# A change to a kernel

A Trainium2 kernel in raw Bass. Each change is traced through the code before it is run; then its result is given, and at the end why.

## The inputs

The reference program's inputs, by name, type and shape:

~~~text
L0_attn_x: float32 [4, 1024, 256]
L0_attn_W_in: float32 [1024, 256]
L0_attn_conv_w: float32 [512, 1, 3]
L0_attn_conv_b: float32 [512]
L0_attn_W_xproj: float32 [96, 512]
L0_attn_W_dt: float32 [512, 64]
L0_attn_b_dt: float32 [512]
L0_attn_A_log: float32 [16]
L0_attn_D: float32 [512]
L0_attn_W_out: float32 [256, 512]
L0_ffn_router_w: float32 [8, 256]
L0_ffn_router_b: float32 [8]
L0_ffn_expert_w: float32 [8, 256, 256]
L0_ffn_expert_b: float32 [8, 256]
L1_attn_wq: float32 [256, 1024]
L1_attn_wk: float32 [256, 1024]
L1_attn_wv: float32 [256, 1024]
L1_attn_wo: float32 [1024, 256]
L1_attn_proj: float32 [64, 64]
L1_attn_w1: float32 [256, 1024]
L1_attn_b1: float32 [1024]
L1_attn_w2: float32 [1024, 256]
L1_attn_b2: float32 [256]
L1_attn_g1: float32 [256]
L1_attn_beta1: float32 [256]
L1_attn_g2: float32 [256]
L1_attn_beta2: float32 [256]
L1_ffn_wqkv: float32 [2, 256, 1536]
L1_ffn_q_scale: float32 [2, 64]
L1_ffn_k_scale: float32 [2, 64]
L1_ffn_wo: float32 [2, 512, 256]
L1_ffn_ln_g: float32 [2, 256]
L1_ffn_ln_b: float32 [2, 256]
L1_ffn_w1: float32 [2, 256, 1364]
L1_ffn_b1: float32 [2, 1364]
L1_ffn_w2: float32 [2, 682, 256]
L1_ffn_b2: float32 [2, 256]
~~~

## The kernel

This version passes the check below. Parts that the changes do not touch are left out, as marked.

~~~python
import concourse.bass as bass
from concourse import mybir
from contextlib import ExitStack
import numpy as np
FP32 = mybir.dt.float32
BF16 = mybir.dt.bfloat16
ALU = mybir.AluOpType
ACT = mybir.ActivationFunctionType
AX = mybir.AxisListType
P = 128
B, L, D = 4, 1024, 256
T = B * L
KD = D // P
BLK = 512
TB = BLK // P
NBLK = T // BLK
NT = T // P
LP = L + 1
EPS = 1e-5
HID, NS, RANK = 512, 16, 64
CT = HID // P
E = 8
H1, DH = 16, 64
FF1 = 1024
H2 = 8
INNER = H2 * DH
HID2 = int(D * 4 * 2 / 3)
MASKED = -1e30
class Turn:
    def __init__(self, pair, side):
        self.pair, self.side = pair, side
        self.i = pair * 2 + side
    def next(self):
        return Turn(self.pair, 1) if self.side == 0 else Turn(self.pair + 1, 0)
    def before(self):
        return Turn(self.pair, 0) if self.side else Turn(self.pair - 1, 1)
# ... lines 37 to 40 left out
    def __init__(self, sem, per=1, credit=0):
        self.sem, self.per, self.credit = sem, per, credit * per
    def at(self, i, k=None):
        return i * self.per + (self.credit + (self.per if k is None else k))
class Transfers:
    def __init__(self, sems, per=1, credit=0):
        self.sems, self.per, self.credit = sems, 16 * per, 16 * per * credit
    def at(self, turn, back=0):
        return turn.pair * self.per + (self.credit + self.per * (1 - back))
    def total(self, pairs):
        return self.credit + self.per * pairs
def give_credit(eng, *counts):
    for c in counts:
        for sem in (c.sems if isinstance(c, Transfers) else [c.sem]):
            eng.sem_inc(sem, c.credit)
class Scope:
    def __init__(self, nc, ctx, tag):
        self.nc, self.ctx, self.tag, self.sems = nc, ctx, tag, []
# ... lines 59 to 64 left out
    def sb(self, name, shape, dt=FP32):
        return self.ctx.enter_context(self.nc.sbuf_tensor(f"{self.tag}_{name}", shape, dt))
    def ps(self, name, shape, dt=FP32):
        return self.ctx.enter_context(self.nc.psum_tensor(f"{self.tag}_{name}", shape, dt))
    def sem(self, name):
        self.sems.append(self.nc.alloc_semaphore(f"{self.tag}_{name}"))
        return self.sems[-1]
    def counter(self, name, per=1, credit=0):
        return Counter(self.sem(name), per, credit)
    def transfer(self, name, per=1, credit=0):
        return Transfers([self.sem(f"{name}{s}") for s in range(2)], per, credit)
# ... lines 76 to 78 left out
        self.loaded, self.total = nc.alloc_semaphore(f"{tag}_loaded"), 0
    def sb(self, name, shape, dt=FP32):
        return self.memory.enter_context(self.nc.sbuf_tensor(f"{self.tag}_{name}", shape, dt))
def tiles_of(rows):
    return rows.rearrange("(t p) d -> p t d", p=P)
def block_rows(stream, turn, shift=0):
# ... lines 85 to 89 left out
        last = nc.vector.bn_stats(sums[:, t, :], x[:, t, :])
# ... lines 91 to 94 left out
        last = nc.vector.bn_aggr(mv[:, t, :], sums[:, t, :])
# ... lines 96 to 103 left out
        last = nc.vector.tensor_scalar(out[:, t, :], x[:, t, :], mv[:, t, 0:1], rstd[:, t:t + 1],
                                       ALU.subtract, ALU.mult)
# ... lines 106 to 109 left out
def state_space_stage(nc, tag, w, src, dst, ident):
# ... lines 111 to 114 left out
    SLOTS = 3
# ... lines 116 to 139 left out
        state = s.sb("state", [P, 2, CT, BLK])
# ... lines 141 to 150 left out
        x_in, after_in = [s.sem(f"x_in{k}") for k in range(SLOTS)], s.sem("after_in")
# ... lines 152 to 157 left out
        tp_ready, hT_ready = s.counter("tp_ready", per=KD), s.counter("hT_ready", per=KD)
# ... lines 159 to 173 left out
        state_ready = s.counter("state_ready", per=CT, credit=2)
# ... lines 175 to 182 left out
        pairs = [low, high]
        FIRST, END = -20, NS * N + 11
        def rows(stream, k):
            return stream[k * BLK:(k + 1) * BLK, :]
# ... lines 187 to 192 left out
            def load(k):
                sp.wait_ge(out_ready.sem, out_ready.at(k - SLOTS))
                sp.dma_start(x[:, k % SLOTS, :, :], tiles_of(rows(src, k))).then_inc(x_in[k % SLOTS], 16)
# ... lines 196 to 755 left out
class MoeWeights(Weights):
    def __init__(self, nc, memory, tag, w):
        super().__init__(nc, memory, tag)
        self.w, self.total = w, 16 * 4
# ... lines 760 to 764 left out
        self.rank = self.sb("rank", [P, E])
    def load(self, sp):
        w = self.w
        sp.dma_start(self.router[:, :, :], w["router"].rearrange("(k p) n -> p k n", p=P)).then_inc(self.loaded, 16)
        sp.dma_start(self.router_b[:, :], w["router_b"].partition_broadcast(P)).then_inc(self.loaded, 16)
        sp.dma_start(self.rank[:, :], w["rank"].partition_broadcast(P)).then_inc(self.loaded, 16)
        sp.dma_start(self.expert_b[:, :], w["expert_b"]).then_inc(self.loaded, 16)
        sp.dma_start(self.experts[:, :, :], w["experts"].rearrange("(k p) n -> p k n", p=P)).then_inc(self.experts_in, 16)
def moe_stage(nc, tag, own, src, dst, ident, upcoming):
    with ExitStack() as ctx:
# ... lines 775 to 777 left out
        experts, router, router_b, expert_b, rank = own.experts, own.router, own.router_b, own.expert_b, own.rank
# ... lines 779 to 784 left out
        best, total, key_max = s.sb("best", [P, TB]), s.sb("total", [P, TB]), s.sb("key_max", [P, TB])
# ... lines 786 to 796 left out
        x_in = s.transfer("x_in")
        sums_ready, mv_ready = s.counter("sums_ready", per=2), s.counter("mv_ready")
        eps_added, rstd_ready, n_ready = s.counter("eps_added"), s.counter("rstd_ready"), s.counter("n_ready")
        tp_ready, hT_ready = s.counter("tp_ready"), s.counter("hT_ready", credit=1)
# ... lines 801 to 807 left out
        y_out = s.transfer("y_out", credit=1)
        block = ctx.enter_context(nc.Block())
        @block.sync
        def _(sp):
            def load(turn):
                sp.dma_start(x[:, turn.side, :, :], flat_rows(src, turn)).then_inc(x_in.sems[turn.side], 16)
# ... lines 814 to 859 left out
        def _(dve):
# ... lines 861 to 906 left out
            def gate_columns(turn):
                dve.wait_ge(gateT_made.sem, gateT_made.at(turn.i))
                nc.vector.tensor_copy(gateT[0:E, turn.side, :], small[0:E, :]).then_inc(gateT_ready.sem, 1)
# ... lines 910 to 920 left out
            dve.wait_ge(own.loaded, own.total)
# ... lines 922 to 927 left out
        def _(pe):
            def transposes(turn):
                pe.wait_ge(n_ready.sem, n_ready.at(turn.i))
                pe.wait_ge(hT_ready.sem, hT_ready.at(turn.i - 1))
# ... lines 932 to 935 left out
            def route(turn):
                pe.wait_ge(hT_ready.sem, hT_ready.at(turn.i))
# ... lines 938 to 948 left out
            def tile(turn, t):
# ... lines 950 to 957 left out
                for pair in range(PAIRS):
                    if t:
                        pe.wait_ge(sum_ready.sem, sum_ready.at(turn.i, (t - 1) * E + 2 * pair + 2))
                    else:
                        pe.wait_ge(sum_ready.sem, sum_ready.at(turn.i - 1, (TB - 1) * E + 2 * pair + 2))
# ... lines 963 to 978 left out
            pe.wait_ge(own.loaded, own.total)
# ... lines 980 to 982 left out
            pe.wait_ge(own.experts_in, 16)
            turns(pe, NBLK, body)
# ... lines 985 to 997 stand in the diff
            sp.dma_start(self.wT[:, j, :, :], w[name].rearrange("(r p) d -> p r d", p=P)).then_inc(self.loaded, 16)
        for j in range(2):
            sp.dma_start(self.proj[j * DH:(j + 1) * DH, :], w["proj"]).then_inc(self.loaded, 16)
# ... lines 1001 to 1034 stand in the diff
        pc = [s.ps(f"pc{k}", [P, 512]) for k in range(3)]
        pt = s.ps("pt", [P, 512])
        score_banks = [pb[0], pb[1], pc[0], pc[1]]
# ... lines 1038 to 1045 stand in the diff
        tp_ready, hT_ready = s.counter("tp_ready"), s.counter("hT_ready", credit=1)
        proj_ready, exp_ready = s.counter("proj_ready", per=6), s.counter("exp_ready", per=4)
        min_ready, phi_ready = s.counter("min_ready", per=4), s.counter("phi_ready", per=4, credit=1)
# ... lines 1049 to 1061 stand in the diff
                at = turn.i * P
# ... lines 1063 to 1089 stand in the diff
            for side in range(2):
                sp.wait_ge(y_out.sems[side], y_out.total(NT // 2))
        @block.gpsimd
        def _(pool):
# ... lines 1094 to 1100 stand in the diff
                i = turn.i
                pool.wait_ge(mv_ready.sem, mv_ready.at(i))
                nc.gpsimd.tensor_tensor(rstd[:, :], mv[:, :, 1], eps[:, :], ALU.add).then_inc(eps_added.sem, 1)
# ... lines 1104 to 1106 left out
                nc.gpsimd.tensor_tensor(rstd2[:, :], mv[:, :, 1], rstd[:, :], ALU.mult).then_inc(eps_added.sem, 1)
                pool.wait_ge(eps_added.sem, eps_added.at(i, 2))
                nc.gpsimd.tensor_tensor(rstd2[:, :], rstd2[:, :], rstd[:, :], ALU.mult).then_inc(eps_added.sem, 1)
                pool.wait_ge(eps_added.sem, eps_added.at(i, 3))
# ... lines 1111 to 1126 stand in the diff
                nc.scalar.activation(wqk[:, j, k, g * 512:(g + 1) * 512], pa[f % 2][:, :], ACT.Copy).then_inc(folded_read.sem, 1)
            def grow(turn):
                for g in range(4):
                    act.wait_ge(proj_ready.sem, proj_ready.at(turn.i, g + 1))
                    act.wait_ge(phi_ready.sem, phi_ready.at(turn.i if g >= 2 else turn.i - 1, g - 1 if g >= 2 else g + 3))
                    nc.scalar.activation(grown[:, g % 2, :], pa[g % 2][:, :], ACT.Exp).then_inc(exp_ready.sem, 1)
            def values(turn, g):
                act.wait_ge(proj_ready.sem, proj_ready.at(turn.i, 5 + g))
                heads = H1 // 2
                nc.scalar.activation(v[:, turn.side, g * heads:(g + 1) * heads, 0:DH],
                                                pa[g][:, :].rearrange("p (h d) -> p h d", d=DH), ACT.Copy).then_inc(v_ready.sem, 1)
            def body(turn, before, more, more2):
# ... lines 1139 to 1158 stand in the diff
            values(Turn(0, 0), 0)
            values(Turn(0, 0), 1)
# ... lines 1161 to 1167 stand in the diff
            def front(turn):
                dve.wait_ge(rstd_ready.sem, rstd_ready.at(turn.i))
                nc.vector.tensor_scalar(h[:, turn.side, :], x[:, turn.side, 0, :], mv[:, 0, 0:1],
                                                   rstd[:, 0:1], ALU.subtract, ALU.mult).then_inc(h_ready.sem, 1)
                dve.wait_ge(h_ready.sem, h_ready.at(turn.i))
                dve.wait_ge(rstd2_ready.sem, rstd2_ready.at(turn.i))
                nc.vector.tensor_scalar(n[:, :], h[:, turn.side, :], rstd2[:, 0:1], None, ALU.mult).then_inc(n_ready.sem, 1)
            def hidden(turn):
                dve.wait_ge(tp_ready.sem, tp_ready.at(turn.i))
                for k in range(KD):
                    last = nc.vector.tensor_scalar(hT[:, k, :], pt[:, k * P:(k + 1) * P], gain[:, k:k + 1],
                                                   offset[:, k:k + 1], ALU.mult, ALU.add)
                last.then_inc(hT_ready.sem, 1)
            def features(turn):
                for g in range(4):
                    dve.wait_ge(exp_ready.sem, exp_ready.at(turn.i, g + 1))
                    nc.vector.tensor_scalar(grown[:, g % 2, :], grown[:, g % 2, :], 1.0, None, ALU.min).then_inc(min_ready.sem, 1)
                    dve.wait_ge(min_ready.sem, min_ready.at(turn.i, g + 1))
                    nc.vector.scalar_tensor_tensor(
# ... lines 1187 to 1192 stand in the diff
                dve.wait_ge(y_out.sems[turn.side], y_out.at(turn, back=1))
                nc.vector.tensor_tensor(y[:, turn.side, :], h_keep[:, :], pt[:, 0:D], ALU.add).then_inc(y_ready.sem, 1)
            def body(turn, before, more, more2):
                i = turn.i
                if before:
                    residual(turn.before())
                if more:
                    hidden(turn.next())
                for g in (2, 3, 0, 1):
                    dve.wait_ge(st_ready.sem, st_ready.at(i, (g + 2) % 4 + 1))
                    nc.vector.tensor_tensor(
# ... lines 1204 to 1234 stand in the diff
            dve.wait_ge(own.loaded, own.total)
            dve.wait_ge(zeroed.sem, zeroed.at(0))
            for j in range(2):
                half = slice(j * DH, (j + 1) * DH)
                last = nc.vector.tensor_copy(proj2[half, half], own.proj[half, :])
            last.then_inc(proj_laid.sem, 1)
            dve.wait_ge(consts.sem, consts.at(0))
            statistics(Turn(0, 0))
# ... lines 1243 to 1248 stand in the diff
            residual(Turn(NT // 2 - 1, 1))
        @block.tensor
        def _(pe):
            pe.wait_ge(own.loaded, own.total)
# ... lines 1253 to 1262 left out
            def transposes(turn):
                pe.wait_ge(n_ready.sem, n_ready.at(turn.i))
                pe.wait_ge(hT_ready.sem, hT_ready.at(turn.i - 1))
                pe.wait_ge(y_ready.sem, y_ready.at(turn.i - 2))
# ... lines 1267 to 1269 left out
            def queries_keys(turn):
                pe.wait_ge(hT_ready.sem, hT_ready.at(turn.i))
                for g in range(4):
                    if g < 2:
                        pe.wait_ge(v_ready.sem, v_ready.at(turn.i - 1, g + 1))
                    else:
                        pe.wait_ge(phi_ready.sem, phi_ready.at(turn.i, g - 1))
                    for r in range(GP):
                        cols = slice((g % 2 * GP + r) * P, (g % 2 * GP + r + 1) * P)
# ... lines 1279 to 1282 left out
            def values(turn, g):
                pe.wait_ge(phi_ready.sem, phi_ready.at(turn.i, 3 + g))
# ... lines 1285 to 1288 left out
            def scores_of(turn, g):
                i, side = turn.i, turn.side
                for j in range(2):
# ... lines 1292 to 1298 stand in the diff
                        ins = nc.tensor.matmul(score_banks[2 * g + j][:, a * P:(a + 1) * P],
                                               qkT[half, side, 1, g * GP + a, :],
                                               qkT[half, side, 0, g * GP + a, :], start=True, stop=True)
                        if a == GP - 1:
                            ins.then_inc(st_ready.sem, 1)
            def body(turn, before, more, more2):
# ... lines 1305 to 1356 stand in the diff
            transposes(Turn(0, 0))
            queries_keys(Turn(0, 0))
# ... lines 1359 to 1361 left out
class FfnWeights(Weights):
# ... lines 1363 to 1365 left out
        self.total = 16 * 6
# ... lines 1367 to 1372 left out
    def load(self, sp):
        w = self.w
        sp.dma_start(self.w1[:, :, :], w["w1"].rearrange("(k p) n -> p k n", p=P)).then_inc(self.loaded, 16)
        sp.dma_start(self.w2[:, :, :], w["w2"].rearrange("(m p) n -> p m n", p=P)).then_inc(self.loaded, 16)
        sp.dma_start(self.b1[:, :, :], w["b1"].rearrange("p (g m) -> p g m", m=self.b1.shape[2])).then_inc(self.loaded, 16)
        sp.dma_start(self.b2[:, :], w["b2"].partition_broadcast(P)).then_inc(self.loaded, 16)
        for v, to in ((w["gain"], self.gain), (w["offset"], self.offset)):
            sp.dma_start(to[:, :], v.rearrange("(k p) -> p k", p=P),
                         allow_slow_non_contiguous=True).then_inc(self.loaded, 16)
def ffn_stage(nc, tag, glu, own, src, shift_src, add_src, out_flat, out_padded, norm_out, ident, upcoming):
# ... lines 1383 to 1386 left out
    with ExitStack() as ctx:
# ... lines 1388 to 1393 left out
        add = s.sb("add", [P, 2, TB, D]) if add_src is not None else None
# ... lines 1395 to 1408 left out
        x_in = s.transfer("x_in", per=1 + 2 * shift_src + (add_src is not None))
# ... lines 1410 to 1413 left out
        hT_ready = s.counter("hT_ready", credit=1)
# ... lines 1415 to 1419 left out
        y_ready = s.counter("y_ready", per=TB, credit=2)
        y_out = s.transfer("y_out", per=(out_flat is not None) + (out_padded is not None and not norm_out), credit=1)
# ... lines 1422 to 1429 left out
        def _(sp):
            def load(turn):
                if shift_src:
                    sp.dma_start(xs[:, turn.side, :, 0:D // 2], block_rows(src, turn)[:, :, 0:D // 2]).then_inc(x_in.sems[turn.side], 16)
                    sp.dma_start(xs[:, turn.side, :, D // 2:D],
                                         block_rows(src, turn, 1)[:, :, D // 2:D]).then_inc(x_in.sems[turn.side], 16)
                    sp.dma_start(x[:, turn.side, :, :], block_rows(src, turn)).then_inc(x_in.sems[turn.side], 16)
                else:
                    sp.dma_start(x[:, turn.side, :, :], flat_rows(src, turn)).then_inc(x_in.sems[turn.side], 16)
                if add_src is not None:
                    sp.dma_start(add[:, turn.side, :, :], flat_rows(add_src, turn)).then_inc(x_in.sems[turn.side], 16)
# ... lines 1441 to 1467 left out
        def _(pool):
# ... lines 1469 to 1475 left out
            def body(turn, more):
# ... lines 1477 to 1481 left out
                first = nc.gpsimd.tensor_tensor(res[:, :, :], x[:, turn.side, :, :], b2_all, ALU.add)
# ... lines 1483 to 1496 left out
        def _(act_eng):
# ... lines 1498 to 1500 left out
            def body(turn, more):
                for m, width in enumerate(widths):
                    if glu:
# ... lines 1504 to 1509 left out
                        bank = up[2 * (m % 2) + (width == P)]
# ... lines 1511 to 1585 left out
        def _(pe):
# ... lines 1587 to 1594 left out
            def body(turn, more):
                pe.wait_ge(hT_ready.sem, hT_ready.at(turn.i))
                for m, width in enumerate(widths):
# ... lines 1598 to 1602 left out
                    for g in range(1 + (glu and width == P)):
                        bank = up[2 * (m % 2) + g] if glu else up[m % 4]
# ... lines 1605 to 1628 left out
class WindowConstants(Weights):
    def __init__(self, nc, memory, tag, w):
        super().__init__(nc, memory, tag)
        self.w, self.total = w, 16
        self.masks = self.sb("masks", [P, 3, 2 * P])
    def load(self, sp):
        w = self.w
        sp.dma_start(self.masks[:, :, :], w["masks"].rearrange("p (a n) -> p a n", n=2 * P)).then_inc(self.loaded, 16)
class WindowWeights(Weights):
    def __init__(self, nc, memory, tag, w, shared, first):
        super().__init__(nc, memory, tag)
        self.w, self.total, self.shared, self.first = w, 16 * 8, shared, first
# ... lines 1641 to 1643 left out
    def load(self, sp):
        w = self.w
        if self.first:
            self.shared.load(sp)
        sp.dma_start(self.wqkv[:, :, :], w["wqkv"].rearrange("(k p) n -> p k n", p=P)).then_inc(self.loaded, 16)
        sp.dma_start(self.wo[:, :, :], w["wo"].rearrange("(r p) n -> p r n", p=P)).then_inc(self.loaded, 16)
        for at, vec in ((0, "q_scale"), (1, "k_scale")):
            sp.dma_start(self.scales[:, at * DH:(at + 1) * DH], w[vec].partition_broadcast(P)).then_inc(self.loaded, 16)
            for j in range(2):
                to = (2 + at) * DH + j * (DH // 2)
                sp.dma_start(self.scales[:, to:to + DH // 2],
                             w[vec][(1 - j) * (DH // 2):(2 - j) * (DH // 2)].partition_broadcast(P))\
                  .then_inc(self.loaded, 16)
def window_attention_stage(nc, tag, own, src, dst, ident, upcoming):
    PR = H2 // 2
    with ExitStack() as ctx:
# ... lines 1660 to 1662 left out
        masks = own.shared.masks
# ... lines 1664 to 1677 left out
        den, rden = s.sb("den", [P, H2]), s.sb("rden", [P, H2])
        probsT = s.sb("probsT", [P, H2, 2, P])
        wide, rden_rows = s.sb("wide", [P, INNER]), s.sb("rden_rows", [P, PR, P])
# ... lines 1681 to 1688 left out
        x_in, res_in = s.transfer("x_in", per=3), s.transfer("res_in")
        table_ready = s.counter("table_ready")
        tp_ready, hT_ready = s.counter("tp_ready"), s.counter("hT_ready", credit=1)
# ... lines 1692 to 1703 left out
        ot_made, rden_ready, oT_ready = s.counter("ot_made"), s.counter("rden_ready"), s.counter("oT_ready", credit=1)
        wide_ready = s.counter("wide_ready")
        spread_made, rows_ready = s.counter("spread_made"), s.counter("rows_ready", credit=1)
        out_ready, y_ready = s.counter("out_ready"), s.counter("y_ready", credit=3)
        y_out = s.transfer("y_out", credit=1)
# ... lines 1709 to 1714 left out
            def load(turn):
                at = row(turn)
                return [(xs[:, turn.side, 0:D // 2], src[bass.ds(at + 1, P), 0:D // 2]),
                        (xs[:, turn.side, D // 2:D], src[bass.ds(at, P), D // 2:D]),
                        (raw[:, turn.side, :], own.w["tables"][bass.ds(turn.i * P, P), :])]
# ... lines 1720 to 1777 left out
        def _(act):
# ... lines 1779 to 1833 left out
            first = Turn(0, 0)
# ... lines 1835 to 1842 left out
        def _(dve):
            give_credit(dve, ss_steps, rot_ready, oT_ready, y_ready, y_out)
            dve.wait_ge(consts.sem, consts.at(0))
            def rotate(turn, j):
# ... lines 1847 to 1849 left out
                half = DH // 2
                def of_table(at, width):
                    return table[:, turn.side, at:at + width].unsqueeze(1).to_broadcast([P, H2, width])
                def heads(a):
# ... lines 1854 to 1929 left out
            first = Turn(0, 0)
# ... lines 1931 to 1940 left out
        def _(pe):
# ... lines 1942 to 1952 left out
            def project(turn, g):
                bank = pa[g % 2]
# ... lines 1955 to 1967 left out
            def scores(turn, g):
# ... lines 1969 to 1977 left out
                for r in range(2):
                    for j in range(2):
                        half = slice(j * DH, (j + 1) * DH)
# ... lines 1981 to 2063 left out
            first = Turn(0, 0)
# ... lines 2065 to 2072 left out
def rotary_tables():
    f = np.float32
    half = np.arange(0, DH, 2, dtype=f)
    inv = (f(1.0) / np.power(f(10000.0), half / f(DH))).astype(f)
    t = np.arange(L, dtype=f)
    freqs = t[:, None] * inv[None, :]
    base = (half + f(0.4 * DH)) / f(1.4 * DH)
    power = (t - f(L // 2)) / f(64.0)
    scale = np.power(base[None, :], power[:, None]).astype(f)
    cos, sin = np.cos(freqs).astype(f), np.sin(freqs).astype(f)
    parts = [cos * scale * f(8), cos / scale, sin * scale * f(8), sin / scale]
    full = [np.concatenate([-a if n >= 2 else a, a], axis=1) for n, a in enumerate(parts)]
    return np.tile(np.concatenate(full, axis=1).astype(f), (B, 1))
def window_masks():
    t, j = np.arange(P)[:, None], np.arange(P)[None, :]
    own, before = np.where(j <= t, 0.0, MASKED), np.where(j >= t, 0.0, MASKED)
    none = np.full((P, P), MASKED)
    return np.concatenate([own, none, own, before, before, own], axis=1).astype(np.float32)
# ... lines 2091 to 2102 left out
def program(nc, a, out):
    def scratch(name, rows):
        return nc.dram_tensor(name, (rows, D), FP32).ap()
# ... lines 2106 to 2108 left out
    with nc.sbuf_tensor("ident", [P, P], FP32) as ident_sb, ExitStack() as memory:
        with nc.semaphore("ident_in") as ident_in, nc.Block() as block:
            @block.sync
            def _(sp):
                sp.dma_start(ident_sb[:, :], a["ident"]).then_inc(ident_in, 16)
                sp.wait_ge(ident_in, 16)
        ident = ident_sb[:, :]
# ... lines 2116 to 2119 left out
        mlp = {k: a["L1_attn_" + v] for k, v in dict(w1="w1", b1="b1", w2="w2", b2="b2", gain="g2", offset="beta2").items()}
        mlp = FfnWeights(nc, memory, "mlp_w", False, mlp)
        shared = WindowConstants(nc, memory, "win_c", {"masks": a["masks"]})
        win = [WindowWeights(nc, memory, f"win{layer}_w",
                             dict({k: a["L1_ffn_" + k][layer] for k in ("wqkv", "wo", "q_scale", "k_scale")},
                                  tables=a["tables"]), shared, layer == 0) for layer in range(2)]
        glu = [FfnWeights(nc, memory, f"glu{layer}_w", True, {k: a["L1_ffn_" + v][layer] for k, v in dict(
            w1="w1", b1="b1", w2="w2", b2="b2", gain="ln_g", offset="ln_b").items()}) for layer in range(2)]
# ... lines 2128 to 2134 stand in the diff
                    experts=a["L0_ffn_expert_w"], expert_b=a["L0_ffn_expert_b"]))
                moe_stage(nc, "moe", moe, x1, x2, ident, lin)
            linear_attention_stage(nc, "lin", lin, x2, xa, ident, mlp)
        ffn_stage(nc, "mlp", False, mlp, xa, False, x2, x3, h3, True, ident, win[0])
        window_attention_stage(nc, "win0", win[0], h3, a0, ident, glu[0])
        ffn_stage(nc, "glu0", True, glu[0], a0, True, None, None, f0, False, ident, win[1])
        window_attention_stage(nc, "win1", win[1], f0, a1, ident, glu[1])
        ffn_stage(nc, "glu1", True, glu[1], a1, True, x3, out, None, False, ident, None)
        nc.clear_and_free_semaphores([shared.loaded])
# ... lines 2144 to 2157 left out
def laid_out(inputs):
    a = {k: np.asarray(v) for k, v in inputs.items()}
    a["L0_attn_x"] = a["L0_attn_x"].reshape(T, D)
    a["L0_attn_conv_w"] = a["L0_attn_conv_w"].reshape(HID, 3)
    for k in ("L0_attn_W_in", "L0_attn_W_xproj", "L0_attn_W_dt", "L0_attn_W_out", "L0_ffn_router_w",
              "L1_attn_wq", "L1_attn_wk"):
        a[k] = a[k].T
    pad = np.zeros((E + P, D), np.float32)
    pad[0:E] = a["L0_ffn_expert_b"]
    a["L0_ffn_expert_b"] = pad[0:P]
# ... lines 2168 to 2177 stand in the diff
    from concourse.bass_utils import run_bass_kernel_spmd
    nc = bacc.Bacc("TRN2", target_bir_lowering=False, num_devices=1)
    arrays = {f"in_{k}": v for k, v in laid_out(inputs).items()}
    aps = {k[3:]: nc.dram_tensor(k, v.shape, mybir.dt.from_np(v.dtype), kind="ExternalInput").ap()
           for k, v in arrays.items()}
    out = nc.dram_tensor("out", (T, D), FP32, kind="ExternalOutput").ap()
# ... lines 2184 to 2186 left out
~~~

## The check

Each version is built for the chip and then run in the instruction-level simulator with its race detector on. The run must end, and the outputs must be finite and agree with the reference within bounds. A version can fail by a data race, a semaphore race, a deadlock, NaN or inf, wrong values, a read of memory that it has not written, or a refusal by the build. The simulator fills memory that was never written with NaN and refuses most reads of bytes that still belong to an earlier tile.

## Change 1, to the kernel above

~~~diff
--- before.py
+++ after.py
@@ -985,13 +985,14 @@
 class LinWeights(Weights):
     def __init__(self, nc, memory, tag, w):
         super().__init__(nc, memory, tag)
-        self.w, self.total = w, 16 * 9
+        self.w, self.total = w, 16 * 10
         self.wT = self.sb("wT", [P, 2, H1 // 2, D])
         self.proj = self.sb("proj", [P, DH])
         self.wv = self.sb("wv", [P, KD, H1 * DH])
         self.wo = self.sb("wo", [P, H1 // 2, D])
         self.gain, self.offset = self.sb("gain", [P, KD]), self.sb("offset", [P, KD])
         self.causal = self.sb("causal", [P, P])
+        self.of_head = self.sb("of_head", [P, H1 // 2, H1])
     def load(self, sp):
         w = self.w
         for j, name in enumerate(("wqT", "wkT")):
@@ -1001,34 +1002,36 @@
         sp.dma_start(self.wv[:, :, :], w["wv"].rearrange("(k p) n -> p k n", p=P)).then_inc(self.loaded, 16)
         sp.dma_start(self.wo[:, :, :], w["wo"].rearrange("(r p) n -> p r n", p=P)).then_inc(self.loaded, 16)
         sp.dma_start(self.causal[:, :], w["causal"]).then_inc(self.loaded, 16)
+        sp.dma_start(self.of_head[:, :, :], w["of_head"].rearrange("p (r h) -> p r h", h=H1)).then_inc(self.loaded, 16)
         for vec, to in ((w["gain"], self.gain), (w["offset"], self.offset)):
             sp.dma_start(to[:, :], vec.rearrange("(k p) -> p k", p=P),
                          allow_slow_non_contiguous=True).then_inc(self.loaded, 16)
 def linear_attention_stage(nc, tag, own, src, dst, ident, upcoming):
     PR = H1 // 2
     GP = 4
-    VW = DH + 1
-    BANKS = [(0, 3), (3, 6), (6, 8)]
     with ExitStack() as ctx:
         s = Scope(nc, ctx, tag)
         s.adopt(own)
         wT, wv, wo, gain, offset, causal = own.wT, own.wv, own.wo, own.gain, own.offset, own.causal
+        of_head = own.of_head
         proj2 = s.sb("proj2", [P, P])
         wqk = s.sb("wqk", [P, 2, KD, H1 * DH])
         minus_half, eps = s.sb("minus_half", [P, 1]), s.sb("eps", [P, 1])
-        x, keep = s.sb("x", [P, 2, 1, D]), s.sb("keep", [P, 2, 1])
+        x = s.sb("x", [P, 2, 1, D])
         sums, mv, rstd, rstd2 = s.sb("sums", [P, 1, 6]), s.sb("mv", [P, 1, 2]), s.sb("rstd", [P, 1]), s.sb("rstd2", [P, 1])
         h, h_keep, n = s.sb("h", [P, 2, D]), s.sb("h_keep", [P, D]), s.sb("n", [P, D])
         hT = s.sb("hT", [P, KD, P])
         qkT = s.sb("qkT", [P, 2, 2, PR, P])
         grown = s.sb("grown", [P, 2, GP * P])
-        v = s.sb("v", [P, 2, H1, VW])
+        v = s.sb("v", [P, 2, H1, DH])
         k_rows = s.sb("k_rows", [P, PR, P])
         scores = s.sb("scores", [P, H1, P])
-        state = s.sb("state", [P, PR, 2 * VW])
-        den = s.sb("den", [P, H1])
-        attn = s.sb("attn", [P, H1, DH])
-        attnT = s.sb("attnT", [P, PR, P])
+        state = s.sb("state", [P, PR, P])
+        ones = s.sb("ones", [P, P])
+        k_sums = s.sb("k_sums", [P, 2, PR, P])
+        den, rden = s.sb("den", [H1, P]), s.sb("rden", [H1, P])
+        rden_rows, attnT, q_k_sums = wT[:, 0, :, 0:P], wT[:, 0, :, P:2 * P], wT[:, 1, :, 0:P]
+        rden_sent = nc.dram_tensor(f"{tag}_rden_sent", (H1, P), FP32).ap()
         y = s.sb("y", [P, 2, D])
         pa = [s.ps(f"pa{k}", [P, 512]) for k in range(2)]
         pb = [s.ps(f"pb{k}", [P, 512]) for k in range(2)]
@@ -1038,8 +1041,7 @@
         zeroed, proj_laid = s.counter("zeroed"), s.counter("proj_laid")
         folded, folded_read = s.counter("folded", per=4 * KD), s.counter("folded_read", per=4 * KD)
         consts = s.counter("consts")
-        x_in, keep_in = s.transfer("x_in"), s.transfer("keep_in")
-        keep_free = s.sem("keep_free")
+        x_in = s.transfer("x_in")
         sums_ready, mv_ready = s.counter("sums_ready", per=2), s.counter("mv_ready")
         eps_added, rstd_ready, rstd2_ready = s.counter("eps_added", per=4), s.counter("rstd_ready"), s.counter("rstd2_ready")
         h_ready, n_ready, kept = s.counter("h_ready"), s.counter("n_ready"), s.counter("kept")
@@ -1049,13 +1051,16 @@
         v_ready = s.counter("v_ready", per=2, credit=1)
         kt_ready, k_rows_ready = s.counter("kt_ready", per=2), s.counter("k_rows_ready", per=2)
         st_ready, scores_ready = s.counter("st_ready", per=4), s.counter("scores_ready", per=4)
-        num_ready, den_steps = s.counter("num_ready", per=3), s.counter("den_steps", per=6)
-        attn_ready = s.counter("attn_ready", per=3)
-        delta_ready, state_ready = s.counter("delta_ready", per=3), s.counter("state_ready", per=3, credit=1)
-        at_ready, attnT_ready = s.counter("at_ready", per=2), s.counter("attnT_ready", per=2, credit=1)
+        sums_made, sums_weighed = s.counter("sums_made", per=2), s.counter("sums_weighed", per=2)
+        den_made, den_kept, rden_ready = s.counter("den_made"), s.counter("den_kept"), s.counter("rden_ready")
+        rden_out, rden_in = s.sem("rden_out"), s.sem("rden_in")
+        num_ready, attn_ready = s.counter("num_ready", per=2), s.counter("attn_ready", per=2, credit=1)
+        delta_ready, state_ready = s.counter("delta_ready"), s.counter("state_ready", credit=1)
         out_ready, y_ready = s.counter("out_ready"), s.counter("y_ready", credit=2)
         y_out = s.transfer("y_out", credit=1)
         block = ctx.enter_context(nc.Block())
+        def kept_on(turn):
+            return 0.0 if (turn.i + 1) % (L // P) == 0 else 1.0
         @block.sync
         def _(sp):
             def rows(stream, turn):
@@ -1063,27 +1068,26 @@
                 return stream[at:at + P, :]
             def load(to, rows_of, turn, sems):
                 sp.dma_start(to, rows_of).then_inc(sems[turn.side], 16)
+            def widen_reciprocals(turn):
+                sp.wait_ge(rden_ready.sem, rden_ready.at(turn.i))
+                sp.dma_start(rden_sent, rden[:, :]).then_inc(rden_out, 16)
+                sp.wait_ge(rden_out, 16 * (turn.i + 1))
+                sp.wait_ge(attn_ready.sem, attn_ready.at(turn.i - 1))
+                for j in range(2):
+                    sp.dma_start(rden_rows[j * DH:(j + 1) * DH, :, :],
+                                 rden_sent[j:H1:2, :].partition_broadcast(DH)).then_inc(rden_in, 16)
             for first in (Turn(0, 0), Turn(0, 1)):
                 load(x[:, first.side, 0, :], rows(src, first), first, x_in.sems)
-                load(keep[:, first.side, :], rows(own.w["keep"], first), first, keep_in.sems)
             upcoming.load(sp)
             def body(turn, before, more, more2):
                 then = Turn(turn.pair + 1, turn.side)
                 if more2:
-                    x_rows, keep_rows = rows(src, then), rows(own.w["keep"], then)
-                if before:
-                    y_rows = rows(dst, turn.before())
-                if more2:
                     sp.wait_ge(h_ready.sem, h_ready.at(turn.i))
-                    load(x[:, turn.side, 0, :], x_rows, then, x_in.sems)
+                    load(x[:, turn.side, 0, :], rows(src, then), then, x_in.sems)
+                widen_reciprocals(turn)
                 if before:
                     sp.wait_ge(y_ready.sem, y_ready.at(turn.i - 1))
-                    sp.dma_start(y_rows, y[:, 1 - turn.side, :]).then_inc(y_out.sems[1 - turn.side], 16)
-                if more2:
-                    sp.wait_ge(k_rows_ready.sem, k_rows_ready.at(turn.i))
-                    sp.wait_ge(state_ready.sem, state_ready.at(turn.i))
-                    sp.sem_inc(keep_free, 1)
-                    load(keep[:, turn.side, :], keep_rows, then, keep_in.sems)
+                    sp.dma_start(rows(dst, turn.before()), y[:, 1 - turn.side, :]).then_inc(y_out.sems[1 - turn.side], 16)
             trailing(sp, body)
             sp.wait_ge(y_ready.sem, y_ready.at(NT - 1))
             sp.dma_start(rows(dst, Turn(NT // 2 - 1, 1)), y[:, 1, :]).then_inc(y_out.sems[1], 16)
@@ -1094,7 +1098,7 @@
             nc.gpsimd.memset(proj2[:, :], 0.0).then_inc(zeroed.sem, 1)
             nc.gpsimd.memset(minus_half[:, :], -0.5)
             nc.gpsimd.memset(state[:, :, :], 0.0)
-            nc.gpsimd.memset(v[:, :, :, DH:VW], 1.0)
+            nc.gpsimd.memset(ones[:, :], 1.0)
             nc.gpsimd.memset(eps[:, :], EPS).then_inc(consts.sem, 1)
             pool.wait_ge(consts.sem, consts.at(0))
             def front(turn):
@@ -1111,16 +1115,26 @@
                 nc.gpsimd.tensor_tensor(rstd2[:, :], rstd2[:, :], eps[:, :], ALU.add).then_inc(eps_added.sem, 1)
                 pool.wait_ge(eps_added.sem, eps_added.at(i, 4))
                 nc.gpsimd.tensor_tensor(rstd2[:, :], rstd2[:, :], minus_half[:, :], ALU.pow).then_inc(rstd2_ready.sem, 1)
+            def weigh_sums(turn):
+                if turn.i:
+                    pool.wait_ge(den_made.sem, den_made.at(turn.i - 1))
+                for g in range(2):
+                    pool.wait_ge(sums_made.sem, sums_made.at(turn.i, g + 1))
+                    pairs = slice(g * GP, (g + 1) * GP)
+                    nc.gpsimd.tensor_tensor(q_k_sums[:, pairs, :], qkT[:, turn.side, 0, pairs, :],
+                                            k_sums[:, turn.side, pairs, :], ALU.mult).then_inc(sums_weighed.sem, 1)
             def body(turn, before, more, more2):
                 if more2:
                     front(Turn(turn.pair + 1, turn.side))
+                if more:
+                    weigh_sums(turn.next())
             front(Turn(0, 0))
+            weigh_sums(Turn(0, 0))
             front(Turn(0, 1))
             trailing(pool, body)
         @block.scalar
         def _(act):
             give_credit(act, v_ready)
-            give_credit(act, attnT_ready)
             for f in range(4 * KD):
                 j, g, k = f // (2 * KD), f // KD % 2, f % KD
                 act.wait_ge(folded.sem, folded.at(0, f + 1))
@@ -1139,20 +1153,15 @@
                 act.wait_ge(h_ready.sem, h_ready.at(turn.i))
                 act.wait_ge(y_ready.sem, y_ready.at(turn.i - 1))
                 nc.scalar.activation(h_keep[:, :], h[:, turn.side, :], ACT.Copy).then_inc(kept.sem, 1)
-                act.wait_ge(keep_in.sems[turn.side], keep_in.at(turn))
                 for g in range(2):
                     act.wait_ge(kt_ready.sem, kt_ready.at(turn.i, g + 1))
                     nc.scalar.activation(
                         k_rows[:, g * GP:(g + 1) * GP, :], pb[g][:, :].rearrange("p (r d) -> p r d", d=P), ACT.Copy,
-                        scale=keep[:, turn.side, :]).then_inc(k_rows_ready.sem, 1)
+                        scale=kept_on(turn)).then_inc(k_rows_ready.sem, 1)
                 if more:
                     grow(turn.next())
+                if more:
                     values(turn.next(), 0)
-                for g in range(2):
-                    act.wait_ge(at_ready.sem, at_ready.at(turn.i, g + 1))
-                    nc.scalar.activation(
-                        attnT[:, g * GP:(g + 1) * GP, :], pb[g][:, :].rearrange("p (r t) -> p r t", t=P), ACT.Copy).then_inc(attnT_ready.sem, 1)
-                if more:
                     values(turn.next(), 1)
             act.wait_ge(consts.sem, consts.at(0))
             grow(Turn(0, 0))
@@ -1161,7 +1170,7 @@
             trailing(act, body)
         @block.vector
         def _(dve):
-            give_credit(dve, hT_ready, phi_ready, state_ready, y_ready, y_out)
+            give_credit(dve, hT_ready, phi_ready, state_ready, attn_ready, y_ready, y_out)
             def statistics(turn):
                 dve.wait_ge(x_in.sems[turn.side], x_in.at(turn))
                 stats_of(nc, dve, x[:, turn.side, :, :], 1, sums, mv, sums_ready, mv_ready, turn.i)
@@ -1187,6 +1196,19 @@
                         qkT[:, turn.side, g // 2, g % 2 * GP:(g % 2 + 1) * GP, :],
                         pa[g % 2][:, :].rearrange("p (r t) -> p r t", t=P), 0.0,
                         grown[:, g % 2, :].rearrange("p (r t) -> p r t", t=P), ALU.max, ALU.add).then_inc(phi_ready.sem, 1)
+            def key_sums(turn):
+                dve.wait_ge(phi_ready.sem, phi_ready.at(turn.i))
+                if turn.i >= 2:
+                    dve.wait_ge(sums_weighed.sem, sums_weighed.at(turn.i - 2))
+                begins = turn.i % (L // P) == 0
+                for g in range(2):
+                    if not begins:
+                        dve.wait_ge(sums_made.sem, sums_made.at(turn.i - 1, g + 1))
+                    for r in range(g * GP, (g + 1) * GP):
+                        last = nc.vector.tensor_tensor_scan(
+                            k_sums[:, turn.side, r, :], ones[:, :], qkT[:, turn.side, 1, r, :],
+                            0.0 if begins else k_sums[:, 1 - turn.side, r, P - 1:P], ALU.mult, ALU.add)
+                    last.then_inc(sums_made.sem, 1)
             def residual(turn):
                 dve.wait_ge(kept.sem, kept.at(turn.i))
                 dve.wait_ge(out_ready.sem, out_ready.at(turn.i))
@@ -1204,31 +1226,31 @@
                         scores[:, g // 2 * 2 * GP + g % 2:(g // 2 + 1) * 2 * GP:2, :],
                         score_banks[g][:, :].rearrange("p (r t) -> p r t", t=P),
                         causal[:, :].unsqueeze(1).to_broadcast([P, GP, P]), ALU.mult).then_inc(scores_ready.sem, 1)
+                dve.wait_ge(den_made.sem, den_made.at(i))
+                nc.vector.tensor_scalar(den[:, :], pc[2][0:H1, 0:P], 1e-6, None, ALU.add).then_inc(den_kept.sem, 1)
+                dve.wait_ge(den_kept.sem, den_kept.at(i))
+                if i:
+                    dve.wait_ge(rden_out, 16 * i)
+                nc.vector.reciprocal(rden[:, :], den[:, :]).then_inc(rden_ready.sem, 1)
                 if more:
                     features(turn.next())
                 if more2:
                     statistics(Turn(turn.pair + 1, turn.side))
-                for c, (lo, hi) in enumerate(BANKS):
-                    heads = 2 * (hi - lo)
-                    bank = pc[c][:, 0:heads * VW].rearrange("p (h e) -> p h e", e=VW)
+                for c in range(2):
                     dve.wait_ge(num_ready.sem, num_ready.at(i, c + 1))
-                    nc.vector.tensor_scalar(den[:, 2 * lo:2 * hi], bank[:, :, DH], 1e-6, None, ALU.add).then_inc(den_steps.sem, 1)
-                    dve.wait_ge(den_steps.sem, den_steps.at(i, 2 * c + 1))
-                    nc.vector.reciprocal(den[:, 2 * lo:2 * hi], den[:, 2 * lo:2 * hi]).then_inc(den_steps.sem, 1)
-                    dve.wait_ge(den_steps.sem, den_steps.at(i, 2 * c + 2))
-                    nc.vector.tensor_tensor(
-                        attn[:, 2 * lo:2 * hi, :], bank[:, :, 0:DH],
-                        den[:, 2 * lo:2 * hi].unsqueeze(2).to_broadcast([P, heads, DH]), ALU.mult).then_inc(attn_ready.sem, 1)
-                dve.wait_ge(keep_in.sems[turn.side], keep_in.at(turn))
-                for c, (lo, hi) in enumerate(BANKS):
-                    dve.wait_ge(delta_ready.sem, delta_ready.at(i, c + 1))
-                    for j in range(2):
-                        half, cols = slice(j * DH, (j + 1) * DH), slice(j * VW, (j + 1) * VW)
-                        bank = pc[c][half, 0:(hi - lo) * 2 * VW].rearrange("p (r e) -> p r e", e=2 * VW)
-                        last = nc.vector.scalar_tensor_tensor(
-                            state[half, lo:hi, cols], state[half, lo:hi, cols], keep[half, turn.side, :],
-                            bank[:, :, cols], ALU.mult, ALU.add)
-                    last.then_inc(state_ready.sem, 1)
+                    dve.wait_ge(rden_in, 32 * (i + 1))
+                    pairs = slice(c * GP, (c + 1) * GP)
+                    nc.vector.tensor_tensor(attnT[:, pairs, :], pc[c][:, :].rearrange("p (r t) -> p r t", t=P),
+                                            rden_rows[:, pairs, :], ALU.mult).then_inc(attn_ready.sem, 1)
+                dve.wait_ge(delta_ready.sem, delta_ready.at(i))
+                for j in range(2):
+                    half = slice(j * DH, (j + 1) * DH)
+                    last = nc.vector.scalar_tensor_tensor(
+                        state[half, :, half], state[half, :, half], kept_on(turn),
+                        pc[2][half, :].rearrange("p (r e) -> p r e", e=DH), ALU.mult, ALU.add)
+                last.then_inc(state_ready.sem, 1)
+                if more:
+                    key_sums(turn.next())
                 if more2:
                     dve.wait_ge(kept.sem, kept.at(i))
                     front(Turn(turn.pair + 1, turn.side))
@@ -1243,6 +1265,7 @@
             front(Turn(0, 0))
             hidden(Turn(0, 0))
             features(Turn(0, 0))
+            key_sums(Turn(0, 0))
             statistics(Turn(0, 1))
             front(Turn(0, 1))
             trailing(dve, body)
@@ -1292,7 +1315,7 @@
                     if g == 0:
                         pe.wait_ge(k_rows_ready.sem, k_rows_ready.at(i, j + 1))
                     else:
-                        pe.wait_ge(state_ready.sem, state_ready.at(i - 1, j + 1))
+                        pe.wait_ge(attn_ready.sem, attn_ready.at(i - 1, j + 1))
                 for a in range(GP):
                     for j in range(2):
                         half = slice(j * DH, (j + 1) * DH)
@@ -1305,52 +1328,46 @@
                 i, side = turn.i, turn.side
                 pe.wait_ge(phi_ready.sem, phi_ready.at(i))
                 for g in range(2):
-                    pe.wait_ge(attnT_ready.sem, attnT_ready.at(i - 1, g + 1))
+                    if i:
+                        pe.wait_ge(scores_ready.sem, scores_ready.at(i - 1, 3 + g))
                     for r in range(GP):
                         last = nc.tensor.transpose(pb[g][:, r * P:(r + 1) * P], qkT[:, side, 1, g * GP + r, :], ident)
                     last.then_inc(kt_ready.sem, 1)
                 scores_of(turn, 1)
+                scores_of(turn, 0)
+                pe.wait_ge(sums_weighed.sem, sums_weighed.at(i))
+                pe.wait_ge(state_ready.sem, state_ready.at(i - 1))
+                for r in range(PR):
+                    last = nc.tensor.matmul(pc[2][0:H1, 0:P], of_head[:, r, :], q_k_sums[:, r, :],
+                                            start=(r == 0), stop=(r == PR - 1))
+                last.then_inc(den_made.sem, 1)
                 if more:
                     transposes(turn.next())
-                scores_of(turn, 0)
-                if more:
                     queries_keys(turn.next())
+                pe.wait_ge(scores_ready.sem, scores_ready.at(i))
                 pe.wait_ge(v_ready.sem, v_ready.at(i))
-                pe.wait_ge(scores_ready.sem, scores_ready.at(i))
-                for c, (lo, hi) in enumerate(BANKS):
-                    pe.wait_ge(state_ready.sem, state_ready.at(i - 1, c + 1))
-                    for r in range(lo, hi):
-                        at = (r - lo) * 2 * VW
-                        nc.tensor.matmul(pc[c][:, at:at + 2 * VW], qkT[:, side, 0, r, :], state[:, r, :],
-                                         start=True, stop=False, skip_group_check=True)
-                        for j in range(2):
-                            last = nc.tensor.matmul(pc[c][:, at + j * VW:at + (j + 1) * VW], scores[:, 2 * r + j, :],
-                                                    v[:, side, 2 * r + j, :], start=False, stop=(j == 1),
-                                                    skip_group_check=True)
-                    last.then_inc(num_ready.sem, 1)
+                for r in range(PR):
+                    nc.tensor.matmul(pc[r // GP][:, r % GP * P:(r % GP + 1) * P], state[:, r, :], qkT[:, side, 0, r, :],
+                                     start=True, stop=False, skip_group_check=True)
+                for r in range(PR):
+                    for j in range(2):
+                        last = nc.tensor.matmul(pc[r // GP][j * DH:(j + 1) * DH, r % GP * P:(r % GP + 1) * P],
+                                                v[:, side, 2 * r + j, :], scores[:, 2 * r + j, :],
+                                                start=False, stop=True, skip_group_check=True)
+                    if r % GP == GP - 1:
+                        last.then_inc(num_ready.sem, 1)
                 pe.wait_ge(k_rows_ready.sem, k_rows_ready.at(i))
-                for c, (lo, hi) in enumerate(BANKS):
-                    pe.wait_ge(attn_ready.sem, attn_ready.at(i, c + 1))
-                    for r in range(lo, hi):
-                        at = (r - lo) * 2 * VW
-                        for j in range(2):
-                            last = nc.tensor.matmul(pc[c][j * DH:(j + 1) * DH, at + j * VW:at + (j + 1) * VW],
-                                                    k_rows[:, r, j * DH:(j + 1) * DH],
-                                                    v[:, side, 2 * r + j, :], start=True, stop=True)
-                    last.then_inc(delta_ready.sem, 1)
+                for r in range(PR):
+                    for j in range(2):
+                        last = nc.tensor.matmul(pc[2][j * DH:(j + 1) * DH, r * DH:(r + 1) * DH],
+                                                k_rows[:, r, j * DH:(j + 1) * DH],
+                                                v[:, side, 2 * r + j, :], start=True, stop=True)
+                last.then_inc(delta_ready.sem, 1)
                 if more:
                     values(turn.next(), 0)
-                pe.wait_ge(attn_ready.sem, attn_ready.at(i))
-                for g in range(2):
-                    pe.wait_ge(scores_ready.sem, scores_ready.at(i, 3 + g))
-                    for r in range(GP):
-                        at = 2 * (g * GP + r)
-                        last = nc.tensor.transpose(pb[g][:, r * P:(r + 1) * P], attn[:, at:at + 2, :], ident)
-                    last.then_inc(at_ready.sem, 1)
-                if more:
                     values(turn.next(), 1)
                     pe.wait_ge(hT_ready.sem, hT_ready.at(turn.next().i))
-                pe.wait_ge(attnT_ready.sem, attnT_ready.at(i))
+                pe.wait_ge(attn_ready.sem, attn_ready.at(i))
                 for r in range(PR):
                     last = nc.tensor.matmul(pt[:, 0:D], attnT[:, r, :], wo[:, r, :], start=(r == 0), stop=(r == PR - 1))
                 last.then_inc(out_ready.sem, 1)
@@ -2128,7 +2145,7 @@
         with ExitStack() as lin_memory:
             lin = {k: a["L1_attn_" + v] for k, v in dict(
                 wqT="wq", wkT="wk", wv="wv", wo="wo", proj="proj", gain="g1", offset="beta1").items()}
-            lin = LinWeights(nc, lin_memory, "lin_w", dict(lin, causal=a["causal"], keep=a["keep"]))
+            lin = LinWeights(nc, lin_memory, "lin_w", dict(lin, causal=a["causal"], of_head=a["of_head"]))
             with ExitStack() as moe_memory:
                 moe = MoeWeights(nc, moe_memory, "moe_w", dict(
                     router=a["L0_ffn_router_w"], router_b=a["L0_ffn_router_b"], rank=a["rank"],
@@ -2168,10 +2185,11 @@
     a.update(gated_ffn(a["L1_ffn_w1"], a["L1_ffn_b1"], a["L1_ffn_w2"]))
     a["L1_attn_b1"] = a["L1_attn_b1"].reshape(FF1 // P, P).T
     a["L0_ffn_expert_w"] = a["L0_ffn_expert_w"].transpose(2, 0, 1).reshape(D, E * D)
-    keep = np.ones((NT, P, 1), np.float32)
-    keep[L // P - 1::L // P] = 0
-    a.update(ident=np.eye(P, dtype=np.float32), rank=np.arange(E, 0, -1).astype(np.float32), causal=np.triu(np.ones((P, P), np.float32)),
-             keep=keep.reshape(T, 1), tables=rotary_tables(), masks=window_masks())
+    of_head = np.zeros((P, H1 // 2, H1), np.float32)
+    for h in range(H1):
+        of_head[h % 2 * DH:(h % 2 + 1) * DH, h // 2, h] = 1
+    a.update(of_head=of_head.reshape(P, -1), ident=np.eye(P, dtype=np.float32), rank=np.arange(E, 0, -1).astype(np.float32), causal=np.triu(np.ones((P, P), np.float32)),
+             tables=rotary_tables(), masks=window_masks())
     return {k: np.ascontiguousarray(v) for k, v in a.items()}
 def kernel(**inputs):
     import concourse.bacc as bacc
~~~

### Trace

1. The hunks in order.
   - `LinWeights`: total goes from 9 to 10 transfers, with `of_head` [128, 8, 16] and its DMA added.
   - Stage buffers: `keep`, `attn` and the widened `v`/`state` go. `ones`, `k_sums`, `den`/`rden` [16, 128] and DRAM `rden_sent` arrive. `rden_rows`, `attnT` and `q_k_sums` become views of `wT`.
   - Counters: the `keep`, `den_steps` and `at`/`attnT` counters go. The `sums_*`, `den_*` and `rden_*` counters come, and `attn_ready` becomes per 2, credit 1.
   - sync: `widen_reciprocals` is added.
   - gpsimd: `ones` memset and `weigh_sums`.
   - scalar: `kept_on` as scale; the `attnT` copies go.
   - vector: `key_sums`, `den`/`rden`, `attnT` and state updates.
   - tensor: waits on `attn_ready` and `scores_ready`, a denominator product in `pc[2]`, numerators in `pc[0]`/`pc[1]`, deltas in `pc[2]`.
   - host: `of_head` replaces `keep`.

2. Does the load count agree? The transfers are two `wT`, two `proj`, `wv`, `wo`, `causal`, `of_head`, gain and offset: 10, matching `16 * 10`. Host `of_head` is [128, 128] after the reshape, and the DMA views it as [128, 8, 16]. This closes.

3. Do the `wT` views clobber weights still in use? Each view is [128, 8, 128], and the three are disjoint.
   - The first write, `q_k_sums` for turn 0, waits `sums_made.at(0, 1)`.
   - That follows `phi_ready`, which follows the query and key products. The folded weights `wqk` come from `pa` behind `folded.at(0, f + 1)`.
   - The fold lines on the tensor queue are left out. However, the queue completes matmuls in program order, and `queries_keys` comes after that prologue. No printed hazard appears.

4. Is the reciprocal round trip ordered? For turn 0, `rden_ready` permits the store, `sp.wait_ge(rden_out, 16)` permits two reads adding 32, and vector waits `rden_in` 32.
   - For turn 1, vector overwrites `rden` after `rden_out` 16. The DRAM overwrite follows `rden_ready` of turn 1, which lies after vector's turn 0 wait of 32 for both reads.
   - The new `rden_rows` write waits `attn_ready.at(0)` = 4, which is credit 2 plus two increments.
   - At turn 31 the values are 512 and 1024. Only one round trip is outstanding at a time, so the shared increments cannot satisfy a wrong wait.

5. Do the running sums wait for each other? `key_sums(0)` starts from 0.0. Turn 1 reads column 127 of side 0 after `sums_made.at(0, g + 1)`.
   - Turn 2 overwrites side 0 after `sums_weighed.at(0)`. Turns 8, 16 and 24 begin anew.
   - Gpsimd reuses `q_k_sums` after `den_made.at(turn.i - 1)`. All its operands are SBUF; `ones` was set before `consts`, which vector awaits.

6. Could the new chain deadlock? For turn i, the denominator product needs `sums_weighed(i)`, which needs `key_sums(i)`. That is issued at the end of vector turn i-1, or in the prologue.
   - Vector's turn i needs the four scores and `den_made`, and the tensor queue issues both before its `queries_keys` for the next turn.
   - That call then waits `phi_ready(i+1)` from vector's `features`, after the reciprocal.
   - Sync handles turn i's reciprocals before it waits for `y_ready(i-1)`, which vector gives at the start of turn i. No cycle appears in the printed waits.

7. Are the `pb`, `pc[0]` and `pc[1]` reuses ordered? Vector evacuates scores in order 2, 3, 0, 1, so `scores_ready.at(i - 1, 3 + g)` covers `pb[g]`. Scores into `pc[0]` and `pc[1]` wait `attn_ready.at(i - 1, j + 1)`. The numerators follow `scores_ready.at(i)`, so the score reads are finished. `attnT` is rewritten after vector's residual waited `out_ready(i-1)`. These close.

8. What orders reuse of `pc[2]`? The denominator product writes `pc[2][0:H1, 0:P]` after `state_ready.at(i - 1)`, so the preceding deltas have been read. Vector then reads it in `nc.vector.tensor_scalar(den[:, :], pc[2][0:H1, 0:P], ...)`, and signals `den_kept`. The deltas overwrite partitions 0:64 and 64:128, columns 0:512, of the same bank.
   - The tensor queue never waits `den_kept`.
   - On turns 0 and 15, `queries_keys(turn.next())` waits `phi_ready.at(turn.i, g - 1)` at g = 2. For turn 0 that is the first `phi_ready` increment of turn 1, issued by `features` after vector waited `den_kept`. The read is therefore finished before the deltas.
   - On turn 31, taking `more` as false there (`trailing` is left out), no `queries_keys` is issued. The waits after the denominator product are `scores_ready.at(31)`, `v_ready.at(31)` and `k_rows_ready.at(31)`.
   - `scores_ready` is 128 before vector reaches the denominator read. `v_ready` comes from values made in turn 30. `k_rows_ready` needs `y_ready(30)` and `kt_ready(31)`, also before that read.
   - `num_ready` is only incremented by the tensor queue. The removed numerator wait `attn_ready.at(i, c + 1)` formerly stood before the deltas.
   
   So vector's read of `pc[2]` at turn 31 and the delta write are unordered. The Trainium skill's PSUM page asks for semaphore protection by bank and quadrant; here even the bytes overlap. The 24 numerator matmuls between them supply time, not an ordering.

9. Do the numerators accumulate correctly? First all eight `state` products go out with `start=True`, four per bank, r = 0, 1, 2, 3 in `pc[0]`. Only then do the `start=False` products come.
   - The Trainium skill's PSUM page says that a first-matmul flag clears written bits over the whole 2 KiB bank in the touched quadrants, not merely its output columns.
   - After r = 3, the bits for r = 0, 1, 2 are clear. Their later `scores` products overwrite the `state` contribution instead of adding. The same happens to r = 4, 5, 6 in `pc[1]`.
   - On turn 0 `state` is zero, so nothing shows. From turn 1 the state is nonzero and twelve of sixteen heads lose it, until a sequence boundary clears it. `skip_group_check=True` does not change the bits.
   
   This is a second fault, in the values.

10. Are the remaining pieces sound? The state update reads `pc[2]` after `delta_ready.at(i)`, and `kept_on` gives zero at turns 7, 15, 23 and 31. The next numerators follow the tensor queue's wait on `state_ready.at(i - 1)`. The output product waits `attn_ready.at(31)` = 66, equal to credit 2 plus 64. No further fault appears here.

11. Two faults remain. The lost state contribution produces finite wrong values, which the comparison sees when the run ends. The unordered `pc[2]` read and write at turn 31 stand on every schedule, and the race detector should meet them during the run, before any comparison. The forecast is a data race first, with wrong values behind it.

Verdict before the run: it fails with a data race (chance of passing: 4 in 100).

### Result

The version failed with a data race.

~~~text
PsumBankConflict: PSUM bank conflict (core 0): PE WRITE(lin_pc2) and the earlier DVE READ(lin_pc2) both use PSUM bank 6, partitions 0-31, and nothing orders them: the earlier instruction is DVE instruction #2484 and engine PE is only synchronized with DVE instructions through #2483.
Prior Instruction I-18470 : DVE TensorScalarPtr wait:S[lin_den_made]>=32 out=[dt.float32@lin_den_set:[[128, 16], [1, 128]]] in=[dt.float32@lin_pc2_set:[[512, 16], [1, 128]], 0.000001] op0=AluOpType.add reverse0=False op1=AluOpType.bypass reverse1=False apply_transpose=False is_tensor_scalar_addr=False is_scalar_tensor_tensor=False is_tensor_tensor_scan=False negate_second_output=False  update:S[lin_den_kept]++1
Current Instruction I-23046 :  PE Matmult wait:S[lin_k_rows_ready]>=64 out=[dt.float32@lin_pc2_set:[[512, 64], [1, 64]]] in=[dt.float32@lin_v_set+1024:[[2048, 128], [1, 64]], dt.float32@lin_k_rows_set:[[1024, 128], [1, 64]]] start_tensor_calc=True stop_tensor_calc=True tile_size=(128, 64) tile_position=(0, 0) 
~~~

## Trying a fix

Step 8 found this. The message's `wait:S[lin_den_made]>=32` read belongs to turn 31; the PE write behind `lin_k_rows_ready>=64` is that turn's first delta product, lacking a `den_kept` wait. Step 9's lost bits need mending too: each pair's `scores` products must follow its own `state` product.

~~~diff
--- before.py
+++ after.py
@@ -1350,5 +1350,4 @@
                     nc.tensor.matmul(pc[r // GP][:, r % GP * P:(r % GP + 1) * P], state[:, r, :], qkT[:, side, 0, r, :],
                                      start=True, stop=False, skip_group_check=True)
-                for r in range(PR):
                     for j in range(2):
                         last = nc.tensor.matmul(pc[r // GP][j * DH:(j + 1) * DH, r % GP * P:(r % GP + 1) * P],
@@ -1358,4 +1357,5 @@
                         last.then_inc(num_ready.sem, 1)
                 pe.wait_ge(k_rows_ready.sem, k_rows_ready.at(i))
+                pe.wait_ge(den_kept.sem, den_kept.at(i))
                 for r in range(PR):
                     for j in range(2):
~~~

`den_kept.at(i)` is i + 1, reached once vector has read `pc[2]`. Vector gets there without needing any delta of turn i, so the wait adds no cycle. With the loops merged, a later `start=True` clears only the bits of finished columns, whose data stays. `num_ready` still rises twice a turn. The remaining risk is a value error or a conflict in left-out lines that the early stop concealed. Chance of passing: 86 in 100.

The patched version passed the check.

The run confirms that the race is gone and the check passes; the patched version was not run on a chip. The `den_kept` wait cures the fault and keeps the change. It gives up only turn 31's possible overlap of the denominator read with the deltas. The loop merge was not tested alone, so no run shows that it was needed. "clears only the bits of finished columns" is false: columns not yet written lose theirs too, harmlessly.

## Why change 1 failed

The Trainium skill's PSUM page decides the case: two engines' accesses are to be ordered per bank and quadrant. Before the change, `attn_ready.at(i, c + 1)` before each bank's deltas covered the vector engine's denominator reads. A chip is exposed too: the products in between give time but no order, and a late read could meet deltas or collide, which that page says raises an error and returns wrong data.

The trace in hindsight. The forecast of a data race was right, and step 8 decided it: turn, bank, overlapping columns and missing `den_kept` wait all match the message.

The claim in step 11 that the comparison sees the lost `state` contribution is not borne out by any run. The first run stopped at the race, and the patched version merged the numerator loops along with adding the wait. The PSUM page's whole-bank clear does imply the loss that step 9 describes, for r = 0 to 2 and 4 to 6, 12 of 16 heads. What the check makes of the split loops is not shown, and nothing was run on a chip.

Step 3 rested on left-out fold lines and step 8 on the left-out `trailing`. The message confirms the latter at `den_made` 32; the pass reports no fault from the former.

To carry over. When a PSUM bank gets a second use within a turn, look for a wait that orders it after the reader, whether on the reader's own completion or on a signal given only after that completion, as `phi_ready` is on the turns before the last. Retrace the last turn, where waits made for the next turn are absent.
